# A change to a kernel

A Trainium2 kernel in Tile for eight cores. Each change is traced through the code before it is run; then its result is given, and at the end why.

## The inputs

From the reference program:

~~~python
kernel_name = 'mk_xattn_ffn_d1_seqx_r8_d7888c'
~~~

The reference program's inputs, by name, type and shape, before any split over the cores:

~~~text
x: bfloat16 [4, 512, 128]
ctx_1024: bfloat16 [4, 32, 128]
L0_xattn_Wq: bfloat16 [128, 128]
L0_xattn_Wk: bfloat16 [128, 128]
L0_xattn_Wv: bfloat16 [128, 128]
L0_xattn_gru_wih: bfloat16 [384, 128]
L0_xattn_gru_whh: bfloat16 [384, 128]
L0_xattn_gru_bih: bfloat16 [384]
L0_xattn_gru_bhh: bfloat16 [384]
L0_xattn_slot_norm_w: bfloat16 [128]
L0_xattn_input_norm_w: bfloat16 [128]
L0_ffn_Wg: bfloat16 [128, 8]
L0_ffn_W1: bfloat16 [8, 128, 512]
L0_ffn_W2: bfloat16 [8, 512, 128]
~~~

## The kernel

This version passes the check below.

~~~python
import concourse.bass as bass
import concourse.tile as tile
from concourse import mybir
from concourse.libnrt import PhysicalAddress, get_dma_mask_from_physical, logical_to_physical_core_id
F = mybir.dt.float32
FR = mybir.dt.float32r
BF = mybir.dt.bfloat16
I32 = mybir.dt.int32
ACT = mybir.ActivationFunctionType
OP = mybir.AluOpType
AX = mybir.AxisListType
NC = 8
B, N, D, M, E, H = 4, 512, 128, 32, 8, 512
TB = N // NC
T = B * TB
HT = T // 2
SCALE = D ** -0.5
EPS = 1e-6
CAP = N // E
W = 64
NS = E * W
F16 = mybir.dt.float16
LN_SET, TANH_SET, GELU_SET = "natural_log_exp_and_others", "exp_and_others", "gelu_apprx_tanh_and_others"
START_WARM, GATHER_WARM, DEN_WARM, GRU_WARM = 7, (1, 2, 2), (3, 2, 3), (4, 4, 1)
def input_shard_spec():
    return {"x": (None, ("core_a", "core_b", "hbm"), None)}
def kernel(tc, ins, outs):
    nc = tc.nc
    V, S, P, G, SY = nc.vector, nc.scalar, nc.tensor, nc.gpsimd, nc.sync
    x, ctx, out = ins["x"], ins["ctx_1024"], outs[0]
    X = lambda n: ins["L0_xattn_" + n]
    WF = lambda n: ins["L0_ffn_" + n]
    groups = [list(range(NC))]
    with tc.sbuf_pool(name="sb", bufs=1) as sb, tc.psum_pool(name="ps", bufs=1) as ps, tc.manual_schedule():
        def st(shape, dt, name):
            return sb.tile(shape, dt, name=name)
        def pt(shape, dt, tag, name):
            return ps.tile(shape, dt, tag=tag, name=name)
        ct = st([128, D], BF, "ct")
        SY.dma_start(out=ct[:], in_=ctx[:, :, :].rearrange("b m d -> (b m) d"))
        xt = st([128, 2, D], BF, "xt")
        S.dma_start(out=xt[:].rearrange("p j d -> p (j d)"),
                    in_=x[:, :, :].rearrange("b (q j) d -> b q (j d)", j=2))
        S.preload_act_table_set(LN_SET)
        wk, wq, wv = st([128, D], BF, "wk"), st([128, D], BF, "wq"), st([128, D], BF, "wv")
        whh, wih = st([128, 3, D], BF, "whh"), st([128, 3, D], BF, "wih")
        vn, vb = st([2, D], BF, "vn"), st([6, D], BF, "vb")
        G.dma_start(out=vn[0:1, :], in_=X("slot_norm_w")[:].rearrange("(c p) -> c p", c=1))
        G.dma_start(out=vn[1:2, :], in_=X("input_norm_w")[:].rearrange("(c p) -> c p", c=1))
        SY.dma_start(out=wk[:], in_=X("Wk")[:, :])
        SY.dma_start(out=wq[:], in_=X("Wq")[:, :])
        SY.dma_start(out=wih[:], in_=X("gru_wih")[:, :].rearrange("(c p) d -> p c d", c=3))
        SY.dma_start(out=wv[:], in_=X("Wv")[:, :])
        SY.dma_start(out=whh[:], in_=X("gru_whh")[:, :].rearrange("(c p) d -> p c d", c=3))
        SY.dma_start(out=vb[0:3, :], in_=X("gru_bih")[:].rearrange("(c p) -> c p", c=3))
        SY.dma_start(out=vb[3:6, :], in_=X("gru_bhh")[:].rearrange("(c p) -> c p", c=3))
        wg = st([128, E], BF, "wg")
        SY.dma_start(out=wg[:], in_=WF("Wg")[:, :])
        w1, w2 = st([128, E, H], BF, "w1"), st([128, E, 4, D], BF, "w2")
        mine = [st([128, 2], F, f"mine{i}") for i in range(3)]
        every = [st([128, NC, 2], F, f"every{i}") for i in range(3)]
        cmine, cevery = st([128, E], F, "cmine"), st([128, NC, E], F, "cevery")
        ymine, yevery = st([128, 2 * D], BF, "ymine"), st([128, NC, 2 * D], BF, "yevery")
        G.memset(yevery[:], 0.0)
        cold = st([128, 128], BF, "cold")
        V.memset(cold[:], 0.0)
        def warm(n, tag="ss"):
            if n:
                pwm = pt([128, 512], F, tag, "pwm")
                for _ in range(n):
                    P.matmul(pwm[:].rearrange("p (a b) -> p a b", a=4), cold[:], cold[:].unsqueeze(1).to_broadcast([128, 4, 128]),
                             start=True, stop=True)
        warm(START_WARM)
        idf, idb, one = st([128, 128], F, "idf"), st([128, 128], BF, "idb"), st([128, 128], F, "one")
        V.memset(one[:], 1.0)
        G.affine_select(out=idf[:], in_=one[:], compare_op=OP.is_equal, fill=0.0, base=0,
                        pattern=[[-1, 128]], channel_multiplier=1)
        G.affine_select(out=idb[:], in_=one[:], compare_op=OP.is_equal, fill=0.0, base=0,
                        pattern=[[-1, 128]], channel_multiplier=1)
        e5, e6 = st([128, 1], F, "e5"), st([128, 1], F, "e6")
        V.memset(e5[:], 1e-5)
        V.memset(e6[:], EPS)
        az = st([128, 128], F, "az")
        onez, blk = st([128, B, 128], FR, "onez"), st([128, 128], FR, "blk")
        V.memset(onez[:].bitcast(F), 0.0)
        V.memset(blk[:].bitcast(F), 0.0)
        for b in range(B):
            c = slice(32 * b, 32 * b + 32)
            V.memset(onez[:, b, c].bitcast(F), 1.0)
            V.memset(blk[c, c].bitcast(F), 1.0)
        vwh, vwl = st([128, 3 * D], FR, "vwh"), st([128, 3 * D], FR, "vwl")
        bmask = st([128, B], F, "bmask")
        V.tensor_copy(bmask[:], blk[:].bitcast(F).rearrange("p (b m) -> p b m", b=B)[:, :, 0])
        with tc.collective(replica_groups=groups, sems=5,
                           shared_outs=[t[:] for t in every] + [cevery[:], yevery[:]]) as cc:
            sems = cc.sems
            def gather(k, dst, src):
                inc = cc.remote_dma_broadcast_einops(dst[:], src[:], remote_sem=sems[k], repeat="R p f -> S p R f")
                cc.wait_inc(sems[k], inc, acquire=[dst[:]])
            oneb, blb, lst, lin, lall = (st([128, 128], BF, n) for n in ("oneb", "blb", "lst", "lin", "lall"))
            G.memset(oneb[:], 1.0)
            G.tensor_copy(blb[:], blk[:].bitcast(F))
            for dst, src, op in ((lst, blb, OP.is_gt), (lin, blb, OP.is_ge), (lall, oneb, OP.is_gt)):
                G.affine_select(out=dst[:], in_=src[:], compare_op=op, fill=0.0, base=0,
                                pattern=[[1, 128]], channel_multiplier=-1)
            iota = st([128, E, W], F16, "iota")
            G.iota(iota[:], pattern=[[4 * W, E], [1, W]], base=-2048, channel_multiplier=0,
                   allow_small_or_imprecise_dtypes=True)
            lpl, base = st([128, 128], BF, "lpl"), st([128, 2, E], BF, "base")
            G.affine_select(out=lpl[:], in_=lall[:], compare_op=OP.not_equal, fill=-2048.0, base=0,
                            pattern=[[1, 128]], channel_multiplier=-1)
            G.memset(base[:], 0.0)
            G.iota(base[0:1, :, :], pattern=[[0, 2], [4 * W, E]], base=0, channel_multiplier=0,
                   allow_small_or_imprecise_dtypes=True)
            stepv, lower = st([128, 2 * NC], F, "stepv"), st([128, NC], F, "lower")
            G.memset(stepv[:], 0.0)
            G.memset(stepv[:, 0:NC], 1.0)
            oh3 = st([128, 2, E], BF, "oh3")
            xs, gT = st([128, NS], BF, "xs"), st([128, 4, NS], BF, "gT")
            cst, cmv, cms, crs = st([128, 6], F, "cst"), st([128, 2], F, "cmv"), st([128, 1], F, "cms"), st([128, 1], F, "crs")
            l1s, mv, rs = st([128, 2, 6], F, "l1s"), st([128, 2, 2], F, "mv"), st([128, 2], F, "rs")
            V.bn_stats(cst[:], ct[:])
            V.bn_aggr(cmv[:], cst[:])
            V.scalar_tensor_tensor(cms[:], cmv[:, 0:1], cmv[:, 0:1], cmv[:, 1:2], OP.mult, OP.add)
            for j in range(2):
                V.bn_stats(l1s[:, j, :], xt[:, j, :])
            for j in range(2):
                V.bn_aggr(mv[:, j, :], l1s[:, j, :])
            S.activation(crs[:], cms[:], ACT.Ln, bias=e6[:])
            S.activation(crs[:], crs[:], ACT.Exp, scale=-0.5)
            cn = st([128, D], F, "cn")
            V.tensor_scalar(cn[:], ct[:], crs[:], None, OP.mult)
            S.activation(rs[:], mv[:, :, 1], ACT.Ln, bias=e5[:])
            S.activation(rs[:], rs[:], ACT.Exp, scale=-0.5)
            pv = pt([128, 2], BF, "r0", "pv")
            P.transpose(pv[:], vn[:], idb[0:2, 0:2])
            pc = pt([128, 128], F, "n0", "pc")
            P.transpose(pc[:], cn[:], idf[:])
            pg = pt([128, 128], F, "sc", "pg")
            P.matmul(pg[:], wk[:], wq[:], start=True, stop=True)
            vT = st([128, 2], F, "vT")
            V.tensor_copy(vT[:], pv[:])
            wslot, winp = vT[:, 0:1], vT[:, 1:2]
            gw, cT = st([128, 128], F, "gw"), st([128, 128], F, "cT")
            s0 = [st([128, D], F, f"s0_{j}") for j in range(2)]
            nmr = st([128, 1], F, "nmr")
            S.copy(gw[:], pg[:])
            V.scalar_tensor_tensor(nmr[:], mv[:, 1, 0:1], -1.0, rs[:, 1:2], OP.mult, OP.mult)
            V.tensor_scalar(cT[:], pc[:], winp, None, OP.mult)
            V.tensor_scalar(s0[0][:], xt[:, 0, :], mv[:, 0, 0:1], rs[:, 0:1], OP.subtract, OP.mult)
            S.activation(s0[1][:], xt[:, 1, :], ACT.Identity, scale=rs[:, 1:2], bias=nmr[:])
            pa = pt([128, 128], F, "n1", "pa")
            P.matmul(pa[:], gw[:], cT[:], start=True, stop=True)
            V.tensor_scalar(az[:], pa[:], wslot, SCALE, OP.mult, OP.mult)
            p0 = pt([128, T], F, "r1", "p0")
            for j in range(2):
                P.transpose(p0[:, j * 128:(j + 1) * 128], s0[j][:], idf[:])
            sT = st([128, T], F, "sT0")
            S.copy(sT[:], p0[:])
            sq = st([128, T], FR, "sq0")
            S.activation(sq[:], p0[:], ACT.Square)
            brz, bhn, bT = st([128, 2], F, "brz"), st([128, 1], F, "bhn"), st([128, 6], F, "bT")
            bin_ = bT[:, 2:3]
            whT, wiT, hv = st([128, 3 * D], F, "whT"), st([128, 3 * D], BF, "wiT"), st([128, 3 * D], F, "hv")
            def value_path_1():
                pi = pt([128, 3 * D], BF, "r0", "pi")
                for c in range(3):
                    P.transpose(pi[:, c * 128:(c + 1) * 128], wih[:, c, :], idb[:])
                S.copy(wiT[:], pi[:])
                pw = pt([128, 3 * D], BF, "z", "pw")
                for c in range(3):
                    P.transpose(pw[:, c * 128:(c + 1) * 128], whh[:, c, :], idb[:])
                V.tensor_copy(whT[:], pw[:])
            def biases():
                pb = pt([128, 6], BF, "r0", "pb")
                P.transpose(pb[:], vb[:], idb[0:6, 0:6])
                V.tensor_copy(bT[:], pb[:])
                V.tensor_copy(wgf[:], wg[:])
                V.tensor_tensor(brz[:], bT[:, 0:2], bT[:, 3:5], OP.add)
                V.tensor_scalar(bhn[:], bT[:, 5:6], 0.5, None, OP.mult)
                V.tensor_scalar(brz[:], brz[:], 0.5, None, OP.mult)
            def value_path_2():
                phv = pt([128, 3 * D], F, "n0", "phv")
                P.matmul(phv[:], wv[:], wiT[:], start=True, stop=True)
                S.copy(hv[:], phv[:])
            def value_path_3():
                pvw = pt([128, 3 * D], F, "n1", "pvw")
                P.matmul(pvw[:], cT[:], hv[:], start=True, stop=True)
                return pvw
            def value_path_4(pvw):
                S.copy(vwh[:], pvw[:])
            def value_path_5(pvw):
                V.tensor_tensor(vwl[:], pvw[:], vwh[:].bitcast(F), OP.subtract)
            wgf, cen = st([128, E], F, "wgf"), st([128, D + E + 1], F, "cen")
            xT = st([128, T], F, "xT")
            def cols(t, b):
                return t[:].rearrange("p (j c) -> p j c", j=2)[:, :, 32 * b:32 * b + 32]
            hs = [slice(0, HT), slice(HT, T)]
            bq = lambda t, h: t[:, hs[h]].rearrange("p (b q) -> p b q", b=B)
            over_b = lambda t, h: t[:, 32 * h:32 * h + 32].unsqueeze(1).to_broadcast([128, B, 32])
            for it in range(3):
                last = it == 2
                pss = pt([128, TB], F, "ss", f"pss{it}")
                psc = pt([128, TB], F, "sc", f"psc{it}")
                if it == 0:
                    value_path_1()
                for b in range(B):
                    r = slice(32 * b, 32 * b + 32)
                    P.matmul(psc[r, :], az[:, r], cols(sT, b), start=True, stop=True, skip_group_check=True)
                for b in range(B):
                    P.matmul(pss[:], onez[:, b, :], cols(sq, b), start=b == 0, stop=b == B - 1)
                rst = st([128, TB], F, f"rst{it}")
                S.activation(rst[:], pss[:], ACT.Ln, scale=1.0 / D, bias=e6[:])
                S.activation(rst[:], rst[:], ACT.Exp, scale=-0.5)
                if it == 0:
                    value_path_2()
                    biases()
                sc, ex = st([128, TB], F, f"sc{it}"), st([128, TB], F, f"ex{it}")
                nm = st([128, 1], F, f"nm{it}")
                V.tensor_tensor_reduce(sc[:], psc[:], rst[:], 1.0, -3.0e38, OP.mult, OP.max, mine[it][:, 0:1])
                V.tensor_scalar(nm[:], mine[it][:, 0:1], -1.0, None, OP.mult)
                S.activation(ex[:], sc[:], ACT.Exp, bias=nm[:], accum_out=mine[it][:, 1:2])
                gather(it, every[it], mine[it])
                if it == 0:
                    pid = G.partition_id()
                    G.tensor_copy(lower[:], stepv[:, bass.ds(NC - pid, NC)])
                    G.tensor_copy(w1[0:1, 0, 0:1], every[0][0:1, 0, 0:1])
                    SY.dma_start(out=w1[:], in_=WF("W1")[:, :, :].rearrange("e d h -> d e h"))
                    SY.dma_start(out=w2[:].rearrange("p e c d -> p e (c d)"),
                                 in_=WF("W2")[:, :, :].rearrange("e (p c) d -> p e (c d)", c=4))
                exz = st([128, T], F, f"exz{it}")
                for h in range(2):
                    V.tensor_tensor(bq(exz[:], h), over_b(ex, h), bmask[:].unsqueeze(2).to_broadcast([128, B, 32]), OP.mult)
                phn = pt([128, T], F, "hn", f"phn{it}")
                P.matmul(phn[:], whT[:, 2 * D:3 * D], sT[:], start=True, stop=True)
                pr = [pt([128, HT], F, f"r{h}", f"pr{h}_{it}") for h in range(2)]
                pz = pt([128, T], F, "z", f"pz{it}")
                hnb, psh = st([128, T], F, f"hnb{it}"), pt([128, T], F, "sc", f"psh{it}")
                if it == 0:
                    pvw = value_path_3()
                P.matmul(pr[0][:], whT[:, 0:D], sT[:, 0:HT], start=True, stop=True)
                P.matmul(pr[1][:], whT[:, 0:D], sT[:, HT:T], start=True, stop=True)
                P.matmul(pz[:], whT[:, D:2 * D], sT[:], start=True, stop=True)
                warm(GATHER_WARM[it])
                V.tensor_scalar(hnb[:], phn[:], 0.5, bhn[:], OP.mult, OP.add)
                cf, cj, z = st([128, NC], F, f"cf{it}"), st([128, NC], F, f"cj{it}"), st([128, 1], F, f"z{it}")
                S.activation(cf[:], every[it][:, :, 0], ACT.Exp, bias=nm[:])
                if it == 0:
                    value_path_4(pvw)
                S.preload_act_table_set(TANH_SET)
                V.tensor_tensor_reduce(cj[:], cf[:], every[it][:, :, 1], 1.0, 0.0, OP.mult, OP.add, z[:])
                V.reciprocal(z[:], z[:])
                at = st([128, TB], FR, f"at{it}")
                V.tensor_scalar(at[:], ex[:], z[:], EPS / M, OP.mult, OP.add)
                pd = pt([128, TB], F, "hn", f"pd{it}")
                P.matmul(pd[:], blk[:], at[:], start=True, stop=True)
                if it == 1:
                    px0 = pt([128, T], BF, "n0", "px0")
                    for j in range(2):
                        P.transpose(px0[:, hs[j]], xt[:, j, :], idb[:])
                    S.copy(xT[:], px0[:])
                    pwg = pt([128, E], F, "n1", "pwg")
                    P.matmul(pwg[:], one[:], wgf[:], start=True, stop=True)
                warm(DEN_WARM[it])
                an, rc, exzz = st([128, T], FR, f"an{it}"), [st([128, 32], F, f"rc{h}_{it}") for h in range(2)], st([128, T], F, f"exzz{it}")
                G.tensor_scalar(exzz[:], exz[:], z[:], None, OP.mult)
                V.tensor_scalar(psh[:], sT[:], 0.5, None, OP.mult)
                if it == 0:
                    value_path_5(pvw)
                for h in range(2):
                    V.reciprocal(rc[h][:], pd[:, 32 * h:32 * h + 32])
                for h in range(2):
                    V.tensor_tensor(bq(an[:], h), bq(exzz[:], h), rc[h][:].unsqueeze(1).to_broadcast([128, B, 32]), OP.mult)
                if it == 1:
                    V.memset(cen[:, D + E:], 1.0 / D)
                    V.scalar_tensor_tensor(cen[:, D:D + E], pwg[:], -1.0 / D, wgf[:], OP.mult, OP.add)
                    V.tensor_scalar(cen[:, 0:D], idf[:], -1.0 / D, None, OP.add)
                pn = [pt([128, HT], F, f"n{h}", f"pn{h}_{it}") for h in range(2)]
                def attend(o, c, t, fresh):
                    w = slice(c * D, (c + 1) * D)
                    P.matmul(o, vwh[:, w], an[:, t], start=fresh, stop=not fresh, skip_group_check=True)
                    P.matmul(o, vwl[:, w], an[:, t], start=False, stop=True, skip_group_check=True)
                for h in range(2):
                    attend(pr[h][:], 0, hs[h], False)
                attend(pz[:], 1, slice(0, T), False)
                for h in range(2):
                    attend(pn[h][:], 2, hs[h], True)
                if last:
                    pxl = [pt([128, D + E + 1], F, f"r{j}", f"pxl{j}") for j in range(2)]
                    xparts = [lambda j=j: P.matmul(pxl[j][:], xT[:, hs[j]], cen[:], start=True, stop=False, skip_group_check=True)
                              for j in range(2)]
                else:
                    xparts = []
                warm(GRU_WARM[it])
                for f in xparts:
                    f()
                rh = [st([128, HT], F, f"rh{h}_{it}") for h in range(2)]
                zh, tz, wz = (st([128, T], F, f"{n}{it}") for n in ("zh", "tz", "wz"))
                nT = st([128, T], F, f"sT{it + 1}")
                sq = st([128, T], FR, f"sq{it + 1}")
                for h in range(2):
                    S.activation(pr[h][:], pr[h][:], ACT.Tanh, scale=0.5, bias=brz[:, 0:1])
                    V.scalar_tensor_tensor(rh[h][:], pr[h][:], 1.0, hnb[:, hs[h]], OP.add, OP.mult)
                S.activation(tz[:], pz[:], ACT.Tanh, scale=0.5, bias=brz[:, 1:2])
                G.tensor_scalar(wz[:], tz[:], -0.5, 0.5, OP.mult, OP.add)
                for h in range(2):
                    V.tensor_tensor(rh[h][:], rh[h][:], pn[h][:], OP.add)
                    S.activation(pn[h][:], rh[h][:], ACT.Tanh, bias=bin_)
                S.preload_act_table_set(LN_SET)
                V.scalar_tensor_tensor(zh[:], tz[:], 1.0, psh[:], OP.add, OP.mult)
                for h in range(2):
                    V.tensor_tensor(pn[h][:], pn[h][:], wz[:, hs[h]], OP.mult)
                for h in range(2):
                    V.tensor_tensor(nT[:, hs[h]], pn[h][:], zh[:, hs[h]], OP.add)
                if not last:
                    G.tensor_tensor(sq[:, hs[0]], nT[:, hs[0]], nT[:, hs[0]], OP.mult)
                    V.tensor_tensor(sq[:, hs[1]], nT[:, hs[1]], nT[:, hs[1]], OP.mult)
                sT = nT
            for j in range(2):
                P.matmul(pxl[j][:], sT[:, hs[j]], cen[:], start=False, stop=True, skip_group_check=True)
            warm(3)
            pxc = [t[:, 0:D] for t in pxl]
            xc, xr = st([128, 2, D], BF, "xc"), st([128, 2, D], F, "xr")
            l2s, mv2, rs2 = st([128, 2, 6], F, "l2s"), st([128, 2, 2], F, "mv2"), st([128, 2], F, "rs2")
            lg, lm, ld = st([128, 2, E + 1], F, "lg"), st([128, 2], F, "lm"), st([128, 2, E], F, "ld")
            for j in range(2):
                V.tensor_copy(lg[:, j, :], pxl[j][:, D:])
                V.bn_stats(l2s[:, j, :], pxc[j])
                S.copy(xc[:, j, :], pxc[j])
            lge, lmb = lg[:, :, 0:E], lm[:].unsqueeze(2).to_broadcast([128, 2, E])
            V.tensor_reduce(lm[:], lge, axis=AX.X, op=OP.max)
            for j in range(2):
                V.bn_aggr(mv2[:, j, :], l2s[:, j, :])
            V.tensor_tensor(oh3[:], lge, lmb, OP.is_equal)
            V.tensor_tensor(ld[:], lge, lmb, OP.subtract)
            S.activation(rs2[:], mv2[:, :, 1], ACT.Ln, bias=e5[:])
            S.activation(rs2[:], rs2[:], ACT.Exp, scale=-0.5)
            for j in range(2):
                S.activation(xr[:, j, :], pxc[j], ACT.Identity, bias=lg[:, j, E:])
            ppo = pt([128, 2, E], F, "z", "ppo")
            pcs = pt([128, 2, E], F, "n1", "pcs")
            pcn, pst = pcs[:, 0, :], pcs[0:1, 1, :]
            mm = lambda o, l, r, first=False: P.matmul(o, l, r, start=first, stop=True, skip_group_check=True)
            mm(ppo[:], oneb[:], base[:], True)
            mm(ppo[:], lpl[:], oh3[:])
            mm(ppo[:, 1, :], oneb[:], oh3[:, 0, :])
            for j in range(2):
                mm(pcn, blb[:], oh3[:, j, :], j == 0)
            for j in range(2):
                mm(pst, oneb[:, 0:1], oh3[:, j, :])
            ppq = pt([128, 2, E], F, "ss", "ppq")
            mm(ppq[:], lst[:], oh3[:], True)
            mm(ppq[:, 0, :], lst[:], oh3[:, 1, :])
            mm(ppq[:, 1, :], lin[:], oh3[:, 0, :])
            pos = st([128, 2], F, "pos")
            V.tensor_reduce(pos[:], ppo[:], axis=AX.X, op=OP.min)
            V.tensor_copy(cmine[:], pcn)
            gather(3, cevery, cmine)
            iof = iota[:].rearrange("p e w -> p (e w)")
            pm = st([128, 2, NS], BF, "pm")
            pxs = [pt([128, T], F, t, f"pxs{h}") for h, t in enumerate(("z", "hn"))]
            for h in range(2):
                c = slice(h * T, (h + 1) * T)
                for j in range(2):
                    V.tensor_scalar(pm[:, j, c], iof[:, c], pos[:, j:j + 1], rs2[:, j:j + 1], OP.is_equal, OP.mult)
                    P.matmul(pxs[h][:], xc[:, j, :], pm[:, j, c], start=j == 0, stop=j == 1)
            gs, ej, gate = st([128, 2], F, "gs"), st([128, 2, E], F, "ej"), st([128, 2], F, "gate")
            for j in range(2):
                S.activation(ej[:, j, :], ld[:, j, :], ACT.Exp, scale=rs2[:, j:j + 1])
            S.preload_act_table_set(GELU_SET)
            si, rsb = st([1, 1], I32, "si"), st([128, 2], BF, "rsb")
            pmT = st([128, 4, 2, 128], BF, "pmT")
            ppm = pt([128, 4, 2, 128], BF, "sc", "ppm")
            def turned(o, src):
                for k in range(4):
                    for j in range(2):
                        yield P.transpose(o[:, k, j, :], src[:, j, k * 128:(k + 1) * 128], idb[:])
            list(turned(ppm, pm))
            V.tensor_reduce(si[:], pst, axis=AX.X, op=OP.max)
            for h in range(2):
                V.tensor_copy(xs[:, h * T:(h + 1) * T], pxs[h][:])
            V.tensor_copy(pmT[:], ppm[:])
            V.tensor_copy(rsb[:], rs2[:])
            V.tensor_reduce(gs[:], ej[:], axis=AX.X, op=OP.add)
            cw, cp, pq, gk = st([128, NC, E], F, "cw"), st([128, E], F, "cp"), st([128, 2, E], F, "pq"), st([128, 2], F, "gk")
            posk = st([128, 3, 2], F, "posk")
            V.tensor_tensor(cw[:], cevery[:], lower[:].unsqueeze(2).to_broadcast([128, NC, E]), OP.mult)
            V.tensor_tensor(gs[:], gs[:], rsb[:], OP.mult)
            V.tensor_reduce(cp[:], cw[:].rearrange("p r e -> p e r"), axis=AX.X, op=OP.add)
            V.reciprocal(gate[:], gs[:])
            V.tensor_tensor(pq[:], ppq[:], cp[:].unsqueeze(1).to_broadcast([128, 2, E]), OP.add)
            V.tensor_scalar(posk[:, 0, :], pos[:], -float(W), None, OP.add)
            V.scalar_tensor_tensor(pq[:], pq[:], float(CAP), oh3[:], OP.is_lt, OP.mult)
            V.tensor_scalar(posk[:, 1, :], pos[:], -float(2 * W), None, OP.add)
            V.tensor_reduce(gk[:], pq[:], axis=AX.X, op=OP.add)
            V.tensor_scalar(posk[:, 2, :], pos[:], -float(3 * W), None, OP.add)
            V.scalar_tensor_tensor(gk[:], gk[:], 1.0, gate[:], OP.min, OP.mult)
            widest = nc.values_load(si[:], min_val=0, max_val=T)
            ph = [[pt([128, 2, T], F, t, f"ph{t}") for t in u] for u in (("r0", "r1"), ("n0", "n1"))]
            pep = [pt([128, 2, D], F, "z", "pep0")] + [pt([128, D], F, t, f"pep{t}") for t in ("ss", "hn")]
            eps = [pep[0][:, 0, :], pep[0][:, 1, :], pep[1][:], pep[2][:]]
            slot = lambda t, e: t[:, e * W:(e + 1) * W]
            def up(o, src, c, experts=range(E)):
                for e in experts:
                    yield P.matmul(o(e), w1[:, e, :].rearrange("p (m c) -> p c m", c=4)[:, c, :], slot(src, e),
                                   start=e == experts[0] and (c % 2 == 0 or len(experts) == E), stop=True, skip_group_check=True)
            def down(o, src, c, experts=range(E), fresh=(0, 1, 4, 5)):
                for e in experts:
                    r = slice((e % 2) * W, (e % 2) * W + W)
                    yield P.matmul(o[e // 2][r, :], src[:, c, e * W:(e + 1) * W], w2[:, e, c, :],
                                   start=c == 0 and e in fresh, stop=c == 3, skip_group_check=True)
            half = [range(0, E // 2), range(E // 2, E)]
            for h in range(2):
                for c in range(4):
                    list(up(lambda e: ph[h][c // 2][:, c % 2, e % 4 * W:e % 4 * W + W], xs, c, half[h]))
            for h in range(2):
                for u in range(2):
                    for a, b in ((0, 1), (1, 2)) if h and u else ((0, 2),):
                        S.activation(gT[:, 2 * u + a:2 * u + b, h * T:(h + 1) * T], ph[h][u][:, a:b, :], ACT.Gelu_apprx_tanh)
            ep, po = st([128, 4, D], BF, "ep"), [pt([128, D], F, f"r{j}", f"po{j}") for j in range(2)]
            def back(t, e, j, ks, first=False):
                for k in ks:
                    op = P.matmul(po[j][:], t[:, k, j, :], e[:, k, :], start=first and k == 0, stop=True, skip_group_check=True)
                return op
            for c in range(4):
                list(down(eps, gT, c, half[0]))
            V.tensor_copy(ep[:, 0:2], pep[0][:])
            for c in range(4):
                list(down(eps, gT, c, half[1], half[1]))
            V.tensor_copy(ep[:, 2], pep[1][:])
            S.copy(ep[:, 3], pep[2][:])
            for j in range(2):
                back(pmT, ep, j, range(2), True)
            pfx, pfh = pt([128, NS], F, "n0", "pfx"), pt([128, NS], F, "sc", "pfh")
            pfp = pt([128, 4, 2, 128], BF, "n1", "pfp")
            pfe = [pt([128, 2, D], F, t, f"pfe{i}") for i, t in enumerate(("hn", "z"))]
            pmk, pmkT = st([128, 2, NS], BF, "pmk"), st([128, 4, 2, 128], BF, "pmkT")
            xk, gk_, ek = st([128, NS], BF, "xk"), st([128, 4, NS], BF, "gk_"), st([128, 4, D], BF, "ek")
            fv, fp, fa, fin = (tc.alloc_semaphore(n) for n in ("fv", "fp", "fa", "fin"))
            def more(k):
                v0, p0, a0 = 3 * (k - 1), 8 * (k - 1) + 2, 4 * (k - 1)
                with nc.If(widest > k * W):
                    for j in range(2):
                        op = V.tensor_scalar(pmk[:, j, :], iof, posk[:, k - 1, j:j + 1], rs2[:, j:j + 1], OP.is_equal, OP.mult)
                    op.then_inc(fv, 1)
                    P.wait_ge(fv, v0 + 1)
                    for j in range(2):
                        P.matmul(pfx[:], xc[:, j, :], pmk[:, j, :], start=j == 0, stop=j == 1)
                    list(turned(pfp, pmk))[-1].then_inc(fp, 1)
                    V.wait_ge(fp, p0 + 1)
                    V.tensor_copy(xk[:], pfx[:])
                    V.tensor_copy(pmkT[:], pfp[:]).then_inc(fv, 1)
                    P.wait_ge(fv, v0 + 2)
                    for c in range(4):
                        if c:
                            P.wait_ge(fa, a0 + c)
                        list(up(lambda e: slot(pfh, e), xk, c))[-1].then_inc(fp, 1)
                        S.wait_ge(fp, p0 + 2 + c)
                        S.activation(gk_[:, c, :], pfh[:], ACT.Gelu_apprx_tanh).then_inc(fa, 1)
                    P.wait_ge(fa, a0 + 4)
                    for c in range(4):
                        op = list(down([t[:, i, :] for t in pfe for i in range(2)], gk_, c))[-1]
                    op.then_inc(fp, 1)
                    V.wait_ge(fp, p0 + 6)
                    V.tensor_copy(ek[:, 0:2], pfe[0][:])
                    V.tensor_copy(ek[:, 2:4], pfe[1][:]).then_inc(fv, 1)
                    P.wait_ge(fv, v0 + 3)
                    for j in range(2):
                        back(pmkT, ek, j, range(4)).then_inc(fp, 1)
                    V.wait_ge(fp, p0 + 8)
                    if k < 3:
                        more(k + 1)
                        nc.end_ifs()
            with tc.tile_critical(done={(fin, 1): [pmT, ep, xc, w1, w2, iota, posk, rs2, idb, pfx, pfh, pfp, pmk, pmkT, xk, gk_, ek, ymine, gk, xr]
                                        + po + pfe}):
                for j in range(2):
                    back(pmT, ep, j, range(2, 4)).then_inc(fp, 1)
                more(1)
                nc.end_ifs()
                for j in range(2):
                    V.wait_ge(fp, j + 1)
                    op = V.scalar_tensor_tensor(ymine[:, j * D:(j + 1) * D], po[j][:], gk[:, j:j + 1], xr[:, j, :], OP.mult, OP.add)
                op.then_inc(fin, 1)
            for arm in tc.SwitchCoreId([mybir.EngineType.Pool], n=256):
                rank = arm.logical % NC
                root = [logical_to_physical_core_id(arm.logical - rank + r, arm.node_id_4, trn_type="TRN2") for r in range(NC)]
                masks = [get_dma_mask_from_physical(p, root[0]) for p in root]
                to = PhysicalAddress.from_phys(root[0])
                assert root[rank] == arm.pa.phys and to.rid == arm.pa.rid
                cc.remote_dma(yevery[:, rank, :], ymine[:], remote_sem=sems[4], pid=to.pnc, routing_id=to.rid,
                              dma_engine_mask=masks[rank])
                if rank == 0:
                    cc.wait_inc(sems[4], sum(bin(m).count("1") for m in masks), acquire=[yevery[:]])
        ov = out[:, :, :].rearrange("b (r q j) d -> b q r (j d)", r=NC, j=2)
        for b in range(B):
            SY.dma_start(out=ov[b], in_=yevery[32 * b:32 * b + 32])
~~~

## The check

Each version is built for the chip and then run in the instruction-level simulator with its race detector on. The run must end, and the outputs must be finite and agree with the reference within bounds. A version can fail by a data race, a semaphore race, a deadlock, NaN or inf, wrong values, a read of memory that it has not written, or a refusal by the build. The simulator fills memory that was never written with NaN and refuses most reads of bytes that still belong to an earlier tile. Tile gives a tile its slot at its first write; tiles of one tag take their slots in the order in which the code first writes them, while other ready work may be reordered; a deadlock over slots is found when the kernel is built.

## Change 1, to the kernel above

~~~diff
--- before.py
+++ after.py
@@ -1,3 +1,4 @@
+import math
 import concourse.bass as bass
 import concourse.tile as tile
 from concourse import mybir
@@ -112,6 +113,8 @@
             G.memset(base[:], 0.0)
             G.iota(base[0:1, :, :], pattern=[[0, 2], [4 * W, E]], base=0, channel_multiplier=0,
                    allow_small_or_imprecise_dtypes=True)
+            euler = st([128, 2, E], F, "euler")
+            G.memset(euler[:], math.e)
             stepv, lower = st([128, 2 * NC], F, "stepv"), st([128, NC], F, "lower")
             G.memset(stepv[:], 0.0)
             G.memset(stepv[:, 0:NC], 1.0)
@@ -326,7 +329,7 @@
             for j in range(2):
                 V.tensor_copy(lg[:, j, :], pxl[j][:, D:])
                 V.bn_stats(l2s[:, j, :], pxc[j])
-                S.copy(xc[:, j, :], pxc[j])
+                S.activation(xr[:, j, :], pxc[j], ACT.Identity, bias=lg[:, j, E:])
             lge, lmb = lg[:, :, 0:E], lm[:].unsqueeze(2).to_broadcast([128, 2, E])
             V.tensor_reduce(lm[:], lge, axis=AX.X, op=OP.max)
             for j in range(2):
@@ -336,7 +339,8 @@
             S.activation(rs2[:], mv2[:, :, 1], ACT.Ln, bias=e5[:])
             S.activation(rs2[:], rs2[:], ACT.Exp, scale=-0.5)
             for j in range(2):
-                S.activation(xr[:, j, :], pxc[j], ACT.Identity, bias=lg[:, j, E:])
+                S.activation(xc[:, j, :], pxc[j], ACT.Copy, scale=rs2[:, j:j + 1])
+            S.preload_act_table_set(GELU_SET)
             ppo = pt([128, 2, E], F, "z", "ppo")
             pcs = pt([128, 2, E], F, "n1", "pcs")
             pcn, pst = pcs[:, 0, :], pcs[0:1, 1, :]
@@ -362,30 +366,58 @@
             for h in range(2):
                 c = slice(h * T, (h + 1) * T)
                 for j in range(2):
-                    V.tensor_scalar(pm[:, j, c], iof[:, c], pos[:, j:j + 1], rs2[:, j:j + 1], OP.is_equal, OP.mult)
+                    V.tensor_scalar(pm[:, j, c], iof[:, c], pos[:, j:j + 1], None, OP.is_equal)
                     P.matmul(pxs[h][:], xc[:, j, :], pm[:, j, c], start=j == 0, stop=j == 1)
             gs, ej, gate = st([128, 2], F, "gs"), st([128, 2, E], F, "ej"), st([128, 2], F, "gate")
-            for j in range(2):
-                S.activation(ej[:, j, :], ld[:, j, :], ACT.Exp, scale=rs2[:, j:j + 1])
-            S.preload_act_table_set(GELU_SET)
-            si, rsb = st([1, 1], I32, "si"), st([128, 2], BF, "rsb")
+            G.tensor_tensor(ld[:], ld[:], rs2[:].unsqueeze(2).to_broadcast([128, 2, E]), OP.mult)
+            G.tensor_tensor(ej[:], euler[:], ld[:], OP.pow)
+            si = st([1, 1], I32, "si")
             pmT = st([128, 4, 2, 128], BF, "pmT")
             ppm = pt([128, 4, 2, 128], BF, "sc", "ppm")
             def turned(o, src):
                 for k in range(4):
                     for j in range(2):
                         yield P.transpose(o[:, k, j, :], src[:, j, k * 128:(k + 1) * 128], idb[:])
-            list(turned(ppm, pm))
             V.tensor_reduce(si[:], pst, axis=AX.X, op=OP.max)
             for h in range(2):
                 V.tensor_copy(xs[:, h * T:(h + 1) * T], pxs[h][:])
+            widest = nc.values_load(si[:], min_val=0, max_val=T)
+            ph = [[pt([128, 2, T], F, t, f"ph{t}") for t in u] for u in (("r0", "r1"), ("n0", "n1"))]
+            pep = [pt([128, 2, D], F, "z", "pep0")] + [pt([128, D], F, t, f"pep{t}") for t in ("ss", "hn")]
+            eps = [pep[0][:, 0, :], pep[0][:, 1, :], pep[1][:], pep[2][:]]
+            slot = lambda t, e: t[:, e * W:(e + 1) * W]
+            def up(o, src, c, experts=range(E)):
+                for e in experts:
+                    yield P.matmul(o(e), w1[:, e, :].rearrange("p (m c) -> p c m", c=4)[:, c, :], slot(src, e),
+                                   start=e == experts[0] and (c % 2 == 0 or len(experts) == E), stop=True, skip_group_check=True)
+            def down(o, src, c, experts=range(E), fresh=(0, 1)):
+                for e in experts:
+                    r = slice((e % 2) * W, (e % 2) * W + W)
+                    yield P.matmul(o[e // 2][r, :], src[:, c, e * W:(e + 1) * W], w2[:, e, c, :],
+                                   start=c == 0 and e in fresh, stop=c == 3, skip_group_check=True)
+            half = [range(0, E // 2), range(E // 2, E)]
+            for h in range(2):
+                for c in range(4):
+                    list(up(lambda e: ph[h][c // 2][:, c % 2, e % 4 * W:e % 4 * W + W], xs, c, half[h]))
+            list(turned(ppm, pm))
+            for h in range(2):
+                for u in range(2):
+                    n = 2 - h * u
+                    S.activation(gT[:, 2 * u:2 * u + n, h * T:(h + 1) * T], ph[h][u][:, 0:n, :], ACT.Gelu_apprx_tanh)
+            ep, po = st([128, 4, D], BF, "ep"), [pt([128, D], F, f"r{j}", f"po{j}") for j in range(2)]
+            def back(t, e, j, ks, first=False):
+                for k in ks:
+                    op = P.matmul(po[j][:], t[:, k, j, :], e[:, k, :], start=first and k == 0, stop=True, skip_group_check=True)
+                return op
+            for c in range(4):
+                list(down(eps, gT, c, half[0]))
+            for c in range(3):
+                list(down(eps, gT, c, half[1], half[1]))
             V.tensor_copy(pmT[:], ppm[:])
-            V.tensor_copy(rsb[:], rs2[:])
             V.tensor_reduce(gs[:], ej[:], axis=AX.X, op=OP.add)
             cw, cp, pq, gk = st([128, NC, E], F, "cw"), st([128, E], F, "cp"), st([128, 2, E], F, "pq"), st([128, 2], F, "gk")
             posk = st([128, 3, 2], F, "posk")
             V.tensor_tensor(cw[:], cevery[:], lower[:].unsqueeze(2).to_broadcast([128, NC, E]), OP.mult)
-            V.tensor_tensor(gs[:], gs[:], rsb[:], OP.mult)
             V.tensor_reduce(cp[:], cw[:].rearrange("p r e -> p e r"), axis=AX.X, op=OP.add)
             V.reciprocal(gate[:], gs[:])
             V.tensor_tensor(pq[:], ppq[:], cp[:].unsqueeze(1).to_broadcast([128, 2, E]), OP.add)
@@ -395,53 +427,16 @@
             V.tensor_reduce(gk[:], pq[:], axis=AX.X, op=OP.add)
             V.tensor_scalar(posk[:, 2, :], pos[:], -float(3 * W), None, OP.add)
             V.scalar_tensor_tensor(gk[:], gk[:], 1.0, gate[:], OP.min, OP.mult)
-            widest = nc.values_load(si[:], min_val=0, max_val=T)
-            ph = [[pt([128, 2, T], F, t, f"ph{t}") for t in u] for u in (("r0", "r1"), ("n0", "n1"))]
-            pep = [pt([128, 2, D], F, "z", "pep0")] + [pt([128, D], F, t, f"pep{t}") for t in ("ss", "hn")]
-            eps = [pep[0][:, 0, :], pep[0][:, 1, :], pep[1][:], pep[2][:]]
-            slot = lambda t, e: t[:, e * W:(e + 1) * W]
-            def up(o, src, c, experts=range(E)):
-                for e in experts:
-                    yield P.matmul(o(e), w1[:, e, :].rearrange("p (m c) -> p c m", c=4)[:, c, :], slot(src, e),
-                                   start=e == experts[0] and (c % 2 == 0 or len(experts) == E), stop=True, skip_group_check=True)
-            def down(o, src, c, experts=range(E), fresh=(0, 1, 4, 5)):
-                for e in experts:
-                    r = slice((e % 2) * W, (e % 2) * W + W)
-                    yield P.matmul(o[e // 2][r, :], src[:, c, e * W:(e + 1) * W], w2[:, e, c, :],
-                                   start=c == 0 and e in fresh, stop=c == 3, skip_group_check=True)
-            half = [range(0, E // 2), range(E // 2, E)]
-            for h in range(2):
-                for c in range(4):
-                    list(up(lambda e: ph[h][c // 2][:, c % 2, e % 4 * W:e % 4 * W + W], xs, c, half[h]))
-            for h in range(2):
-                for u in range(2):
-                    for a, b in ((0, 1), (1, 2)) if h and u else ((0, 2),):
-                        S.activation(gT[:, 2 * u + a:2 * u + b, h * T:(h + 1) * T], ph[h][u][:, a:b, :], ACT.Gelu_apprx_tanh)
-            ep, po = st([128, 4, D], BF, "ep"), [pt([128, D], F, f"r{j}", f"po{j}") for j in range(2)]
-            def back(t, e, j, ks, first=False):
-                for k in ks:
-                    op = P.matmul(po[j][:], t[:, k, j, :], e[:, k, :], start=first and k == 0, stop=True, skip_group_check=True)
-                return op
-            for c in range(4):
-                list(down(eps, gT, c, half[0]))
-            V.tensor_copy(ep[:, 0:2], pep[0][:])
-            for c in range(4):
-                list(down(eps, gT, c, half[1], half[1]))
-            V.tensor_copy(ep[:, 2], pep[1][:])
-            S.copy(ep[:, 3], pep[2][:])
-            for j in range(2):
-                back(pmT, ep, j, range(2), True)
             pfx, pfh = pt([128, NS], F, "n0", "pfx"), pt([128, NS], F, "sc", "pfh")
-            pfp = pt([128, 4, 2, 128], BF, "n1", "pfp")
-            pfe = [pt([128, 2, D], F, t, f"pfe{i}") for i, t in enumerate(("hn", "z"))]
+            pfp = ph[1][1][:].rearrange("p a b -> p (a b)").bitcast(BF).rearrange("p (k j c) -> p k j c", k=4, j=2)
             pmk, pmkT = st([128, 2, NS], BF, "pmk"), st([128, 4, 2, 128], BF, "pmkT")
             xk, gk_, ek = st([128, NS], BF, "xk"), st([128, 4, NS], BF, "gk_"), st([128, 4, D], BF, "ek")
             fv, fp, fa, fin = (tc.alloc_semaphore(n) for n in ("fv", "fp", "fa", "fin"))
             def more(k):
-                v0, p0, a0 = 3 * (k - 1), 8 * (k - 1) + 2, 4 * (k - 1)
+                v0, p0, a0 = 3 * (k - 1) + 2, 8 * (k - 1) + 3, 4 * (k - 1) + 2
                 with nc.If(widest > k * W):
                     for j in range(2):
-                        op = V.tensor_scalar(pmk[:, j, :], iof, posk[:, k - 1, j:j + 1], rs2[:, j:j + 1], OP.is_equal, OP.mult)
+                        op = V.tensor_scalar(pmk[:, j, :], iof, posk[:, k - 1, j:j + 1], None, OP.is_equal)
                     op.then_inc(fv, 1)
                     P.wait_ge(fv, v0 + 1)
                     for j in range(2):
@@ -449,7 +444,7 @@
                     list(turned(pfp, pmk))[-1].then_inc(fp, 1)
                     V.wait_ge(fp, p0 + 1)
                     V.tensor_copy(xk[:], pfx[:])
-                    V.tensor_copy(pmkT[:], pfp[:]).then_inc(fv, 1)
+                    V.tensor_copy(pmkT[:], pfp).then_inc(fv, 1)
                     P.wait_ge(fv, v0 + 2)
                     for c in range(4):
                         if c:
@@ -459,11 +454,13 @@
                         S.activation(gk_[:, c, :], pfh[:], ACT.Gelu_apprx_tanh).then_inc(fa, 1)
                     P.wait_ge(fa, a0 + 4)
                     for c in range(4):
-                        op = list(down([t[:, i, :] for t in pfe for i in range(2)], gk_, c))[-1]
+                        op = list(down(eps, gk_, c, fresh=(0, 1, 4, 5, 6, 7)))[-1]
                     op.then_inc(fp, 1)
                     V.wait_ge(fp, p0 + 6)
-                    V.tensor_copy(ek[:, 0:2], pfe[0][:])
-                    V.tensor_copy(ek[:, 2:4], pfe[1][:]).then_inc(fv, 1)
+                    V.tensor_copy(ek[:, 0:2], pep[0][:])
+                    for i in range(2):
+                        op = V.tensor_copy(ek[:, 2 + i], pep[1 + i][:])
+                    op.then_inc(fv, 1)
                     P.wait_ge(fv, v0 + 3)
                     for j in range(2):
                         back(pmkT, ek, j, range(4)).then_inc(fp, 1)
@@ -471,14 +468,27 @@
                     if k < 3:
                         more(k + 1)
                         nc.end_ifs()
-            with tc.tile_critical(done={(fin, 1): [pmT, ep, xc, w1, w2, iota, posk, rs2, idb, pfx, pfh, pfp, pmk, pmkT, xk, gk_, ek, ymine, gk, xr]
-                                        + po + pfe}):
+            with tc.tile_critical(done={(fin, 1): [pmT, ep, xc, w1, w2, iota, posk, gT, idb, pfx, pfh, pmk, pmkT, xk, gk_, ek, ymine, gk, xr]
+                                        + po + pep + [ph[1][1]]}):
+                S.activation(gT[:, 3, T:NS], ph[1][1][:, 1, :], ACT.Gelu_apprx_tanh).then_inc(fa, 1)
+                V.tensor_copy(ep[:, 0:2], pep[0][:]).then_inc(fv, 1)
+                P.wait_ge(fa, 1)
+                list(down(eps, gT, 3, half[1]))[-1].then_inc(fp, 1)
+                V.wait_ge(fp, 1)
+                V.tensor_copy(ep[:, 2], pep[1][:]).then_inc(fv, 1)
+                S.wait_ge(fp, 1)
+                S.copy(ep[:, 3], pep[2][:]).then_inc(fa, 1)
+                P.wait_ge(fv, 1)
+                for j in range(2):
+                    back(pmT, ep, j, range(2), True)
+                P.wait_ge(fv, 2)
+                P.wait_ge(fa, 2)
                 for j in range(2):
                     back(pmT, ep, j, range(2, 4)).then_inc(fp, 1)
                 more(1)
                 nc.end_ifs()
                 for j in range(2):
-                    V.wait_ge(fp, j + 1)
+                    V.wait_ge(fp, j + 2)
                     op = V.scalar_tensor_tensor(ymine[:, j * D:(j + 1) * D], po[j][:], gk[:, j:j + 1], xr[:, j, :], OP.mult, OP.add)
                 op.then_inc(fin, 1)
             for arm in tc.SwitchCoreId([mybir.EngineType.Pool], n=256):
~~~

### Trace

1. The hunks, in order.
 - `import math`.
 - New `euler` [128,2,E] fp32, a GpSimd memset.
 - `xr` moves ahead of the argmax. `xc` becomes `ACT.Copy` with `scale=rs2`, later on ScalarE. The GELU preload moves up.
 - `pm` drops the rs2 factor. `ej` becomes a GpSimd multiply and `pow`. `rsb` and its multiply go.
 - `values_load`, the `ph`/`pep`/`po` tiles, `up`, and most of `down` move ahead of the gating arithmetic. The transposes into `ppm` move after `up`.
 - `pfe` goes and `pep` takes its place. `pfp` becomes a bf16 view of `ph[1][1]`, tag n1.
 - `more` gets new semaphore bases. The critical section gains the last gelu, the last `down` chunk, the `ep` copies and the first `back`.
 - The `done` list changes, and the final wait becomes `j + 2`.

2. Scale algebra. Before, `pm` held rs2, so xs = xc·rs2, and `pmT` carried a bf16 rs2 that `gs*rsb` divided out. Now `S.activation(xc[:, j, :], pxc[j], ACT.Copy, scale=rs2[:, j:j + 1])` scales the data, and `pm` and `pmk` are 0/1. `pmT` then carries no factor, so gate = 1/gs is right without `rsb`. `pmk` in `more` drops the factor too, so the overflow path agrees.

3. Is the scale operand legal? It is a [128,1] fp32 SBUF pointer with an immediate bias. The Trainium skill's ScalarE page allows per-partition scale pointers and says copy is in every table set. `rs2` is written by the preceding Exp, and Tile tracks it. The input is PSUM and the output is bf16 in SBUF.

4. The early `xr`: `bias=lg[:, j, E:]` is written by `V.tensor_copy(lg[:, j, :], pxl[j][:, D:])` earlier in the same trip. `xr` and `pxc` are otherwise unchanged. This closes on that line.

5. Table set. After the moved preload, does any Exp or Ln remain on ScalarE? The `ej` Exp is deleted. What follows is gelu and `S.copy`. Nothing needs the earlier set.

6. `G.tensor_tensor(ej[:], euler[:], ld[:], OP.pow)`: all operands are SBUF fp32 [128,2,8]. `euler` is fully memset. `ld` is at most 0 before scaling by positive rs2, so the result lies in [0,1], with 1 at the maximum; gs is at least 1. The value is exp(ld·rs2), as before. The Trainium skill does not say whether this engine takes `pow` in a two-tensor form; that remains a residual risk.

7. Slots by tag.
 - r0, r1: `pxl`, then `ph[0]`, then `po`. The `pxl` readers (lg, bn_stats, xr, xc) all come before `up`; the `ph[0]` gelus come before `po`.
 - n1: `pcs`, then `ph[1][1]`. The readers `cmine` and `si` precede `up`.
 - z and hn: `pxs`, then `pep`; the `xs` copies precede.
 - sc: `psh`, then `ppm`, then `pfh`; the `pmT` copy precedes the critical section.
 - n0: `ph[1][0]` is read by gelu before `pfx`.
 - ss: `ppq`, then `pep[1]`, and this one is inverted. `down(eps, gT, c, half[1], half[1])` with e=4 comes in the code before `V.tensor_tensor(pq[:], ppq[:], ...)`.

8. Can the ss inversion deadlock? TensorE's first write to `pep[1]` must wait for VectorE's read of `ppq`. That read needs `cp`, hence `cw`, `cevery` and `lower`. VectorE work ahead of it: the `pmT` copy needs `list(turned(ppm, pm))`, which TensorE issues before any `down`; `gs` needs `ej` from GpSimd. `cevery` comes from gather 3, whose source `cmine` was ready earlier. Nothing there needs `down(half[1])`. Between that `down` and the critical section TensorE has no instruction that VectorE awaits. The ready VectorE work can go ahead, the slot frees, and there is no cycle.

9. Are the flags in `down` right? For half[0], fresh=(0,1): e=0 starts on partitions 0–63 and e=1 on 64–127 of bank z, clearing both pairs of quadrants. e=2,3 write the other columns with clear bits and overwrite. For half[1], 4 and 5 start in bank ss, 6 and 7 in bank hn. In `more`, `fresh=(0, 1, 4, 5, 6, 7)` does the same for the three banks. c=3 in the critical section accumulates without start.

10. gelu coverage. n = 2 − h·u gives 2, 2, 2, 1. So gT[:, 0:4, 0:256] and gT[:, 0:3, 256:512] are written outside. `range(3)` for half[1] reads only chunks 0–2. The critical section's first line writes gT[:,3,256:512], and `P.wait_ge(fa, 1)` precedes the `down` that reads it.

11. Semaphore counts, prelude. fa: 1 (gelu), 2 (`ep[:,3]`). fv: 1 (`ep[:,0:2]`), 2 (`ep[:,2]`). fp: 1 (`down`), 2 and 3 (`back`). TensorE waits fv≥1 before k=0,1 and fv≥2, fa≥2 before k=2,3. VectorE and ScalarE wait fp≥1 before reading `pep[1]`, `pep[2]`. Each semaphore is incremented by one engine only, so no other engine's increment can fill a wait.

12. `more(1)`: v0=2, p0=3, a0=2. `pmk` gives fv 3, transposes fp 4, `pmkT` fv 4, ups fp 5–8, gelus fa 3–6, `down` fp 9, `ek` fv 5, backs fp 10 and 11 = p0+8. k=2: v0=5, p0=11, a0=6. k=3: v0=8, p0=19, a0=10. The strides 3, 8 and 4 match. If no branch is taken, the final waits 2 and 3 name the two `back` increments.

13. Reuse hazards. `pfp` overwrites `ph[1][1]`: its last reader is the gelu with fa=1, awaited, and the earlier n=1 gelu sits ahead of it on ScalarE's strict FIFO. `pep` is overwritten in `more` after fv≥2 and fa≥2, covering all three `ep` copies; at k=2, fv≥v0+3 of k=1 covers the `ek` copies. `pfh` is rewritten within a pass after fa≥a0+c, and in the next pass after fa≥a0+4. `xk`, `pmk` and `pmkT` are rewritten after VectorE's p0+8 wait.

14. Bank conflicts in the critical section: while TensorE writes ss and hn, ScalarE has finished n1 and VectorE reads z. Later VectorE reads ss, ScalarE hn, TensorE r0/r1. All are different banks.

15. The view: `ph[1][1]` is 512 fp32 = 2048 bytes = 1024 bf16 = 4·2·128. Each transpose writes 128 contiguous bf16 from a 256-byte offset, so pairs fill aligned words. `pmkT` reads only what was transposed.

16. `done` list: `pep`, `ph[1][1]`, `gT` and `po` are added; `rs2` is no longer used inside. `euler` adds 64 bytes, and the PSUM tags remain eight. `widest` is loaded after `si` is reduced.

17. Weighing. The riskiest access is `pfp` over `ph[1][1]`, closed by `P.wait_ge(fa, 1)`; the ss inversion closes on the independent VectorE chain. What remains is the legality of `pow` on GpSimd. The forecast is a pass.

Verdict before the run: it passes the check (chance of passing: 80 in 100).

### Result

The version passed the check.

## Why change 1 passed

A near version deadlocked:

~~~text
concourse.bass_interp.DeadlockException: Deadlock detected!
Tile pfp_799 (needed by I-1495, InstRemoteWaitInc from kernel.py::470) is waiting for a slot of tag 'n1' of pool 'ps' (bufs=1); all of that tag's slots are held by phn1_701.
If the tiles on a line above must be live at the same time, raise bufs= for their tag or give some of them another tag.
Core 0, ins I-1496, InstRemoteWaitInc from kernel.py::470 deadlocked waiting for instruction I-1495, InstRemoteWaitInc from kernel.py::470 to start in instruction I-1496
Core 0, ins I-1497, InstRemoteWaitInc from kernel.py::470 deadlocked waiting for instruction I-1496, InstRemoteWaitInc from kernel.py::470 to start in instruction I-1497
[cut]
~~~

From that version to this one (the hunks that bear on the fault; 2 others are left out):

~~~diff
--- before.py
+++ after.py
@@ -429,6 +429,5 @@
             V.scalar_tensor_tensor(gk[:], gk[:], 1.0, gate[:], OP.min, OP.mult)
             pfx, pfh = pt([128, NS], F, "n0", "pfx"), pt([128, NS], F, "sc", "pfh")
-            pfp = pt([128, 4, 2, 128], BF, "n1", "pfp")
-            pfe = [pt([128, 2, D], F, t, f"pfe{i}") for i, t in enumerate(("hn", "z"))]
+            pfp = ph[1][1][:].rearrange("p a b -> p (a b)").bitcast(BF).rearrange("p (k j c) -> p k j c", k=4, j=2)
             pmk, pmkT = st([128, 2, NS], BF, "pmk"), st([128, 4, 2, 128], BF, "pmkT")
             xk, gk_, ek = st([128, NS], BF, "xk"), st([128, 4, NS], BF, "gk_"), st([128, 4, D], BF, "ek")
@@ -456,9 +455,11 @@
                     P.wait_ge(fa, a0 + 4)
                     for c in range(4):
-                        op = list(down([t[:, i, :] for t in pfe for i in range(2)], gk_, c))[-1]
+                        op = list(down(eps, gk_, c, fresh=(0, 1, 4, 5, 6, 7)))[-1]
                     op.then_inc(fp, 1)
                     V.wait_ge(fp, p0 + 6)
-                    V.tensor_copy(ek[:, 0:2], pfe[0][:])
-                    V.tensor_copy(ek[:, 2:4], pfe[1][:]).then_inc(fv, 1)
+                    V.tensor_copy(ek[:, 0:2], pep[0][:])
+                    for i in range(2):
+                        op = V.tensor_copy(ek[:, 2 + i], pep[1 + i][:])
+                    op.then_inc(fv, 1)
                     P.wait_ge(fv, v0 + 3)
                     for j in range(2):
@@ -468,6 +469,6 @@
                         more(k + 1)
                         nc.end_ifs()
-            with tc.tile_critical(done={(fin, 1): [pmT, ep, xc, w1, w2, iota, posk, gT, idb, pfx, pfh, pfp, pmk, pmkT, xk, gk_, ek, ymine, gk, xr]
-                                        + po + pfe + pep + [ph[1][1]]}):
+            with tc.tile_critical(done={(fin, 1): [pmT, ep, xc, w1, w2, iota, posk, gT, idb, pfx, pfh, pmk, pmkT, xk, gk_, ek, ymine, gk, xr]
+                                        + po + pep + [ph[1][1]]}):
                 S.activation(gT[:, 3, T:NS], ph[1][1][:, 1, :], ACT.Gelu_apprx_tanh).then_inc(fa, 1)
                 V.tensor_copy(ep[:, 0:2], pep[0][:]).then_inc(fv, 1)
~~~

The easiest place to break was a PSUM slot needed inside the critical section. Its first line, `S.activation(gT[:, 3, T:NS], ph[1][1][:, 1, :], ...)`, still reads the n1 tile, and `done` lists `ph[1][1]`, so n1 stays held until `fin`.

The near version also declared `pfp = pt([128, 4, 2, 128], BF, "n1", "pfp")`, first written in the same section. The message says `pfp_799`, needed by I-1495, waits for n1 while `phn1_701` holds it. Counting from its hunk header, the message's line 470 is `with tc.tile_critical(...)`. So the slot is wanted by an instruction that the section's `with` line makes (the message does not say whether at entry or exit), and its holder is still read inside the section. That the hold ends at `done` is likely, inferred from the code and the message.

This version makes `pfp` a view of `ph[1][1]`, so no second tile asks for n1. The near version's `pfe` on hn and z likely had the same conflict with `pep`, though the printed part of the message does not name it. `down(eps, gk_, c, ...)` reuses `pep` instead.

Sharing the bytes is safe because `P.wait_ge(fa, 1)` puts the gelu's read before the transposes, and `fv` 2 with `fa` 2 put the `ep` copies before `pep` is rewritten.

The kernel before change 1 could take a separate `pfp`: all its gelus that read `ph` and all its `ep` copies stood outside the section.

The trace in hindsight. Steps 13 and 15 carried the forecast by closing the byte reuse of `ph[1][1]`. Step 7's tag list has no tile after `ph[1][1]` on n1, which agrees with the code. But no step states that a tile first written in the section needs its slot while tiles read there are still held, the rule the near version broke.

Step 16 is false where it says "`pep`, `ph[1][1]`, `gT` and `po` are added": `po` was already in the list, as `+ po + pfe`. Those added are `pep`, `ph[1][1]` and `gT`; `pfp`, `pfe` and `rs2` leave.

The semaphore counts in steps 11 and 12 recount correctly. The pass settles step 6's doubt for the build and simulator: `pow` on GpSimd was accepted. It does not settle it for a chip (not run).

To carry over. When reads of a PSUM tile move into a critical section, check that no other tile of the same one-buffer tag is first written there. If the section reuses the bytes through a view, find the wait that puts the old reader first.
